# Rework of the filler matmuls that keep TensorE active in the `attention1` stage: their count, their places in the step and their PSUM targets

A Trainium2 kernel in raw Bass, reviewed for correctness before it was run.

## The reference

~~~python
import numpy as np
import jax
import jax.numpy as jnp
def _softmax(x, axis=-1):
    return jax.nn.softmax(x, axis=axis)
def _gelu(x):
    return jax.nn.gelu(x, approximate=True)
def _silu(x):
    return jax.nn.silu(x)
def _sigmoid(x):
    return jax.nn.sigmoid(x)
def _layernorm(x, axis=-1, eps=1e-05):
    m = jnp.mean(x, axis=axis, keepdims=True)
    v = jnp.var(x, axis=axis, keepdims=True)
    return (x - m) / jnp.sqrt(v + eps)
def _scatter_add(tgt, idx, src, axis=0):
    return tgt.at[idx].add(src)
def _segment_sum(src, seg, n):
    return jax.ops.segment_sum(src, seg, n)
kernel_name = 'mk_flamingo_gated_d2_seqx_r8_2f57c0'
def setup_inputs(seed: int=0):
    np.random.seed(seed)
    _w = jnp.asarray
    def _rec_inputs():
        import jax
        import jax.numpy as jnp
        _rk = jax.random.key(seed)
        x = -0.0003929 + 0.9999 * jax.random.normal(jax.random.fold_in(_rk, 1), (32, 64, 256), jnp.float32)
        _lenS = 64 - jax.random.randint(jax.random.fold_in(_rk, 7), (32,), 0, max(1, 64 // 4) + 1, jnp.int32)
        _lenS2 = 64 - jax.random.randint(jax.random.fold_in(_rk, 8), (32,), 0, max(1, 64 // 4) + 1, jnp.int32)
        _ctx_2048P = jax.random.normal(jax.random.fold_in(_rk, 11), (32, 16, 256), jnp.float32)
        _ctx_2048c = jax.random.dirichlet(jax.random.fold_in(_rk, 511), 0.3 * jnp.ones((16,), jnp.float32), (32, 64))
        _ctx_2048t = jnp.einsum('bsk,bkd->bsd', _ctx_2048c, _ctx_2048P)
        _ctx_2048t = _ctx_2048t * jax.lax.rsqrt(jnp.mean(jnp.square(_ctx_2048t)) + 1e-12) * 0.953939
        ctx_2048 = 2.81802e-05 + 1.00001 * (_ctx_2048t + 0.3 * jax.random.normal(jax.random.fold_in(_rk, 611), (32, 64, 256), jnp.float32))
        _g = jax.random.normal(jax.random.fold_in(_rk, 9001), (2, 2), jnp.float32)
        _g = jnp.sign(_g) * jnp.maximum(jnp.abs(_g), 1.0) + (_g == 0) * 1.0
        g_xattn = _g[0]
        g_ffn = _g[1]
        return (x, ctx_2048, g_xattn, g_ffn)
    x, ctx_2048, g_xattn, g_ffn = _rec_inputs()
    def _L0_xattn_setup():
        import jax, jax.numpy as jnp
        import numpy as np
        NUM_HEADS = 8
        def _proj(W, x):
            return jnp.einsum('oi,bin->bon', W, x)
        def _split_heads(x, h):
            B, D, N = x.shape
            return x.reshape(B, D, h, N // h).transpose(2, 0, 1, 3)
        def _mha(XQ, XK, XV, Wq, Wk, Wv, Wo):
            B, D, N = XQ.shape
            h = NUM_HEADS
            Nh = N // h
            q = _split_heads(_proj(Wq, XQ), h)
            k = _split_heads(_proj(Wk, XK), h)
            v = _split_heads(_proj(Wv, XV), h)
            scores = jnp.einsum('hbdn,hben->hbde', q, k) / jnp.sqrt(jnp.asarray(Nh, q.dtype))
            p = jax.nn.softmax(scores, axis=-1)
            out = jnp.einsum('hbde,hben->hbdn', p, v)
            attn_heads = out.transpose(1, 2, 0, 3).reshape(B, D, N)
            return _proj(Wo, XQ - attn_heads)
        key = jax.random.key(seed)
        ks = jax.random.split(key, 7)
        B, D, N = (16, 64, 256)
        sc = 1.0 / np.sqrt(D)
        return {'X_Query': jax.random.normal(ks[0], (B, D, N), jnp.float32), 'X_Key': jax.random.normal(ks[1], (B, D, N), jnp.float32), 'X_Value': jax.random.normal(ks[2], (B, D, N), jnp.float32), 'W_q': jax.random.normal(ks[3], (D, D), jnp.float32) * sc, 'W_k': jax.random.normal(ks[4], (D, D), jnp.float32) * sc, 'W_v': jax.random.normal(ks[5], (D, D), jnp.float32) * sc, 'W_o': jax.random.normal(ks[6], (D, D), jnp.float32) * sc}
    _L0_xattn_all = _L0_xattn_setup()
    _L0_xattn_in = {k: v for k, v in _L0_xattn_all.items() if k in ('W_q', 'W_k', 'W_v', 'W_o')}
    del _L0_xattn_all
    def _L0_ffn_setup():
        import jax, jax.numpy as jnp
        import numpy as np
        def _sparsify_2to4(h):
            B, S, I = h.shape
            g = h.reshape(B, S, I // 4, 4)
            a = jnp.abs(g)
            _, idx = jax.lax.top_k(a, 2)
            pos = jnp.arange(4)
            mask = (pos == idx[..., 0:1]) | (pos == idx[..., 1:2])
            return (g * mask.astype(g.dtype)).reshape(B, S, I)
        key = jax.random.key(seed)
        k1, k2, k3, k4 = jax.random.split(key, 4)
        B, S, H, I = (4, 256, 256, 1024)
        x = jax.random.normal(k1, (B, S, H), dtype=jnp.float32)
        w_gate = jax.random.normal(k2, (H, I), dtype=jnp.float32) / np.sqrt(H)
        w_up = jax.random.normal(k3, (H, I), dtype=jnp.float32) / np.sqrt(H)
        w_down = jax.random.normal(k4, (I, H), dtype=jnp.float32) / np.sqrt(I)
        return {'x': x, 'w_gate': w_gate, 'w_up': w_up, 'w_down': w_down}
    _L0_ffn_all = _L0_ffn_setup()
    _L0_ffn_in = {k: v for k, v in _L0_ffn_all.items() if k in ('w_gate', 'w_up', 'w_down')}
    del _L0_ffn_all
    def _L1_xattn_setup():
        import jax, jax.numpy as jnp
        import numpy as np
        N_HEAD = 8
        key = jax.random.key(seed)
        k1, k2, k3 = jax.random.split(key, 3)
        B, D, L = (4, 128, 256)
        q = jax.random.normal(k1, (B, D, L), dtype=jnp.float32)
        k = jax.random.normal(k2, (B, D, L), dtype=jnp.float32)
        v = jax.random.normal(k3, (B, D, L), dtype=jnp.float32)
        gamma = jnp.ones((), dtype=jnp.float32)
        return {'q': q, 'k': k, 'v': v, 'gamma': gamma}
    _L1_xattn_all = _L1_xattn_setup()
    _L1_xattn_in = {k: v for k, v in _L1_xattn_all.items() if k in ('gamma',)}
    del _L1_xattn_all
    def _L1_ffn_setup():
        import jax, jax.numpy as jnp
        import numpy as np
        E = 8
        TOP_K = 2
        D = 256
        DE = 176
        DS = 352
        B, S = (2, 256)
        key = jax.random.key(seed)
        ks = jax.random.split(key, 8)
        std = 0.02
        return {'x': jax.random.normal(ks[0], (B, S, D), jnp.float32), 'W_router': jax.random.normal(ks[1], (D, E), jnp.float32) * std, 'We_gate': jax.random.normal(ks[2], (E, D, DE), jnp.float32) * std, 'We_up': jax.random.normal(ks[3], (E, D, DE), jnp.float32) * std, 'We_down': jax.random.normal(ks[4], (E, DE, D), jnp.float32) * std, 'Ws_gate': jax.random.normal(ks[5], (D, DS), jnp.float32) * std, 'Ws_up': jax.random.normal(ks[6], (D, DS), jnp.float32) * std, 'Ws_down': jax.random.normal(ks[7], (DS, D), jnp.float32) * std}
    _L1_ffn_all = _L1_ffn_setup()
    _L1_ffn_in = {k: v for k, v in _L1_ffn_all.items() if k in ('W_router', 'We_gate', 'We_up', 'We_down', 'Ws_gate', 'Ws_up', 'Ws_down')}
    del _L1_ffn_all
    return {'x': x, 'ctx_2048': ctx_2048, 'g_xattn': g_xattn, 'g_ffn': g_ffn, 'L0_xattn_W_q': _L0_xattn_in['W_q'], 'L0_xattn_W_k': _L0_xattn_in['W_k'], 'L0_xattn_W_v': _L0_xattn_in['W_v'], 'L0_xattn_W_o': _L0_xattn_in['W_o'], 'L0_ffn_w_gate': _L0_ffn_in['w_gate'], 'L0_ffn_w_up': _L0_ffn_in['w_up'], 'L0_ffn_w_down': _L0_ffn_in['w_down'], 'L1_xattn_gamma': _L1_xattn_in['gamma'], 'L1_ffn_W_router': _L1_ffn_in['W_router'], 'L1_ffn_We_gate': _L1_ffn_in['We_gate'], 'L1_ffn_We_up': _L1_ffn_in['We_up'], 'L1_ffn_We_down': _L1_ffn_in['We_down'], 'L1_ffn_Ws_gate': _L1_ffn_in['Ws_gate'], 'L1_ffn_Ws_up': _L1_ffn_in['Ws_up'], 'L1_ffn_Ws_down': _L1_ffn_in['Ws_down']}
def reference(x, ctx_2048, g_xattn, g_ffn, L0_xattn_W_q, L0_xattn_W_k, L0_xattn_W_v, L0_xattn_W_o, L0_ffn_w_gate, L0_ffn_w_up, L0_ffn_w_down, L1_xattn_gamma, L1_ffn_W_router, L1_ffn_We_gate, L1_ffn_We_up, L1_ffn_We_down, L1_ffn_Ws_gate, L1_ffn_Ws_up, L1_ffn_Ws_down):
    import jax
    import jax.numpy as jnp
    def _L0_xattn_ref(X_Query, X_Key, X_Value, W_q, W_k, W_v, W_o):
        import jax, jax.numpy as jnp
        import numpy as np
        NUM_HEADS = 8
        def _proj(W, x):
            return jnp.einsum('oi,bin->bon', W, x)
        def _split_heads(x, h):
            B, D, N = x.shape
            return x.reshape(B, D, h, N // h).transpose(2, 0, 1, 3)
        def _mha(XQ, XK, XV, Wq, Wk, Wv, Wo):
            B, D, N = XQ.shape
            h = NUM_HEADS
            Nh = N // h
            q = _split_heads(_proj(Wq, XQ), h)
            k = _split_heads(_proj(Wk, XK), h)
            v = _split_heads(_proj(Wv, XV), h)
            scores = jnp.einsum('hbdn,hben->hbde', q, k) / jnp.sqrt(jnp.asarray(Nh, q.dtype))
            p = jax.nn.softmax(scores, axis=-1)
            out = jnp.einsum('hbde,hben->hbdn', p, v)
            attn_heads = out.transpose(1, 2, 0, 3).reshape(B, D, N)
            return _proj(Wo, XQ - attn_heads)
        return _mha(X_Query, X_Key, X_Value, W_q, W_k, W_v, W_o)
    def _L0_ffn_ref(x, w_gate, w_up, w_down):
        import jax, jax.numpy as jnp
        import numpy as np
        def _sparsify_2to4(h):
            B, S, I = h.shape
            g = h.reshape(B, S, I // 4, 4)
            a = jnp.abs(g)
            _, idx = jax.lax.top_k(a, 2)
            pos = jnp.arange(4)
            mask = (pos == idx[..., 0:1]) | (pos == idx[..., 1:2])
            return (g * mask.astype(g.dtype)).reshape(B, S, I)
        h = jax.nn.silu(jnp.einsum('bsh,hi->bsi', x, w_gate)) * jnp.einsum('bsh,hi->bsi', x, w_up)
        h_sparse = _sparsify_2to4(h)
        return jnp.einsum('bsi,ih->bsh', h_sparse, w_down)
    def _L1_xattn_ref(q, k, v, gamma):
        import jax, jax.numpy as jnp
        import numpy as np
        N_HEAD = 8
        B, Dq, Lq = q.shape
        Dv, Lk = (v.shape[-2], v.shape[-1])
        h = N_HEAD
        dq = Dq // h
        dv = Dv // h
        qh = q.reshape(B, h, dq, Lq)
        kh = k.reshape(B, h, dq, Lk)
        vh = v.reshape(B, h, dv, Lk)
        scale = 1.0 / jnp.sqrt(jnp.asarray(dq, dtype=q.dtype))
        qk = jnp.einsum('bhdq,bhdl->bhql', qh, kh) * scale
        sm = jax.nn.softmax(qk, axis=-1)
        ret = jnp.einsum('bhql,bhdl->bhdq', sm, vh)
        ret = ret.reshape(B, Dv, Lq)
        return gamma * ret
    def _L1_ffn_ref(x, W_router, We_gate, We_up, We_down, Ws_gate, Ws_up, Ws_down):
        import jax, jax.numpy as jnp
        import numpy as np
        E = 8
        TOP_K = 2
        D = 256
        DE = 176
        DS = 352
        B, S = (2, 256)
        b, s, d = x.shape
        shared = jax.nn.silu(x @ Ws_gate) * (x @ Ws_up) @ Ws_down
        scores = jax.nn.softmax(x @ W_router, axis=-1)
        topk_vals, topk_idx = jax.lax.top_k(scores, TOP_K)
        onehot = jax.nn.one_hot(topk_idx, E, dtype=x.dtype)
        combine = jnp.einsum('bsk,bske->bse', topk_vals, onehot)
        combine = combine.reshape(b * s, E)
        xf = x.reshape(b * s, d)
        h = jax.nn.silu(jnp.einsum('td,edh->eth', xf, We_gate)) * jnp.einsum('td,edh->eth', xf, We_up)
        y_all = jnp.einsum('eth,ehd->etd', h, We_down)
        routed = jnp.einsum('etd,te->td', y_all, combine)
        return routed.reshape(b, s, d) + shared
    x = x + jnp.tanh(g_xattn[0]) * _L0_xattn_ref(_layernorm(x, axis=-1), ctx_2048, ctx_2048, L0_xattn_W_q, L0_xattn_W_k, L0_xattn_W_v, L0_xattn_W_o)
    x = x + jnp.tanh(g_ffn[0]) * _L0_ffn_ref(_layernorm(x, axis=-1), L0_ffn_w_gate, L0_ffn_w_up, L0_ffn_w_down)
    x = x + jnp.tanh(g_xattn[1]) * _L1_xattn_ref(_layernorm(x, axis=-1), ctx_2048, ctx_2048, L1_xattn_gamma)
    x = x + jnp.tanh(g_ffn[1]) * _L1_ffn_ref(_layernorm(x, axis=-1), L1_ffn_W_router, L1_ffn_We_gate, L1_ffn_We_up, L1_ffn_We_down, L1_ffn_Ws_gate, L1_ffn_Ws_up, L1_ffn_Ws_down)
    return x
_drawn_inputs = setup_inputs
def setup_inputs(seed=0):
    import zlib
    import numpy as np
    out = dict(_drawn_inputs(seed))
    spreads = {'g_ffn': (-1.0, 0.6)}
    factors = {'L1_ffn_W_router': 8.0,
     'L1_ffn_We_gate': 8.0,
     'L1_ffn_We_up': 8.0,
     'L1_ffn_We_down': 8.0,
     'L1_ffn_Ws_gate': 3.687,
     'L1_ffn_Ws_up': 3.653,
     'L1_ffn_Ws_down': 3.652}
    for name, (base, spread) in spreads.items():
        noise = np.random.default_rng([zlib.crc32(name.encode()), seed]).standard_normal(out[name].shape)
        drawn = base * np.exp(spread * noise) if base else spread * noise
        out[name] = jnp.asarray(drawn.astype(out[name].dtype))
    for name, factor in factors.items():
        out[name] = (out[name] * factor).astype(out[name].dtype)
    return out
~~~

## The kernel before

This version passed the check below.

Parts that the change does not touch are left out, as marked.

~~~python
from contextlib import ExitStack
import concourse.bass as bass
from concourse import mybir
F32 = mybir.dt.float32
F32R = mybir.dt.float32r
I32 = mybir.dt.int32
BF16 = mybir.dt.bfloat16
ACT = mybir.ActivationFunctionType
ALU = mybir.AluOpType
AX_X = mybir.AxisListType.X
P = 128
BATCH, SEQ, D = 32, 64, 256
TOK = BATCH * SEQ
TILES = TOK // P
DC = D // P
EPS = 1e-5
H0 = 8
N0 = D // H0
SCALE0 = float(N0) ** -0.5
H1 = 8
D1 = SEQ // H1
SCALE1 = float(D1) ** -0.5
UNITS = P // D1
QUADS = UNITS // 4
QROWS = 3 * D1
UROWS = 32
KROWS = QROWS + 1
HALF = UNITS // 2
GT = 4
GN = GT * P
GROUPS = TILES // GT
XT = TILES + 1
EARLY, LATE = slice(0, TILES - GT), slice(TILES - GT, XT)
# ... lines 34 to 36 left out
E, DE, DS = 8, 176, 352
TOP = 2
DEB = DE - P
DUP = 64
SHC = -(-DS // P)
LASTM = DS - (SHC - 1) * P
PARTS = 2
PT = TILES // PARTS
PART_TILES = (TOP * TOK // PARTS + E * (P - 1)) // P
TILES1 = PARTS * PART_TILES
PAIRS1 = TILES1 // 2
class Step:
# ... lines 49 to 52 left out
    def plus(self, k):
        q, slot = divmod(self.slot + k, self.unroll)
        return Step(self.rnd + q, slot, self.unroll)
    def inside(self, count):
        return not self.known or 0 <= self.n < count
def run_steps(eng, body, count, lag, unroll, head=0):
    head = max(head, -(-lag // unroll))
    tail = count // unroll
    for n in range(head * unroll):
        body(Step(n // unroll, n % unroll, unroll))
    with eng.Fori(head, tail) as r:
        for slot in range(unroll):
            body(Step(r, slot, unroll))
    for n in range(tail * unroll, count + lag):
        body(Step(n // unroll, n % unroll, unroll))
def after(eng, sem, step, per=1, k=None):
# ... lines 69 to 91 left out
MEMBERS = (0, 3, 1, 2)
LAST = Step(GROUPS - 1, 0, 1)
# ... lines 94 to 154 left out
class Operands:
# ... lines 156 to 160 left out
    def add_slot(self, sb):
        n = len(self.q)
        self.q.append(sb(f"qop{n}", [P, QUADS, D], F32R))
        self.k.append(sb(f"kop{n}", [P, QUADS, D], F32R))
    def clear(self, pool, slot):
        pool.memset(raw(self.k[slot][:]), 1.0).then_inc(self.cleared, 1)
    def load_k(self, sp, d, t, h):
        quads = slice(2 * h, 2 * h + 2)
        rows = d["kop"].rearrange("t (g v) r n -> t v r g n", g=QUADS)
        for v in range(4):
            src = rows[t.n, v] if t.known else rows[bass.ds(t.n, 1), v].rearrange("o r g n -> (o r) g n")
# ... lines 172 to 204 left out
def attention0(nc, sem, keep, d):
    x_all, norm, ident, gates = keep["x_all"], keep["norm"], keep["ident"], keep["gates"]
    sel_out, sel_den = keep["sel_out"], keep["sel_den"]
    with ExitStack() as ctx:
        def sb(name, shape, dt):
            return ctx.enter_context(nc.sbuf_tensor(name, shape, dt))
        banks = [ctx.enter_context(nc.psum_tensor(f"a0_bank{i}", [P, 512], F32)) for i in range(8)]
        qk_ps, v_ps, s_ps = banks[0:2], banks[2], banks[3:5]
        pt_ps, o_ps, proj_ps = banks[5], banks[6], banks[7]
        w_raw = sb("w_raw", [P, 5, P], F32)
# ... lines 215 to 251 left out
        def _(sp):
# ... lines 253 to 264 left out
            def step(s):
# ... lines 266 to 278 left out
                if t.inside(TILES):
                    after(sp, khi_ready, t)
                    after(sp, klo_ready, t)
                    rows = d["kop"].rearrange("t u r n -> t r u n")
                    rows = rows[t.n] if t.known else rows[bass.ds(t.n, 1)].rearrange("o r u n -> (o r) u n")
                    for part, src in enumerate((k_hi, k_lo, k_hi)):
# ... lines 285 to 383 left out
        def _(pe):
# ... lines 385 to 390 left out
            def step(s):
                t, u = s.plus(-1), s.plus(-2)
                if s.inside(TILES):
# ... lines 394 to 397 left out
                    for m, src in ((0, xn), (1, ctx_t)):
                        for c in range(DC):
                            o = (2 * m + c) * P
                            mm = pe.matmul(qk_ps[s.slot][:, o:o + P], lhsT=src[:, s.slot, c * P:(c + 1) * P], rhs=w_t[:, m],
                                           start=True, stop=True)
                    mm.then_inc(qk_done, 1)
                    after(pe, v_ready, s.plus(-1))
                    after(pe, v_odd_ready, s.plus(-1))
                    for b in range(2):
                        mm = pe.matmul(v_ps[:, b * D:(b + 1) * D], lhsT=w_t[:, 3 + b], rhs=ctx_t[:, s.slot], start=True, stop=True)
                    mm.then_inc(v_done, 1)
                if t.inside(TILES):
# ... lines 410 to 414 left out
                if s.inside(TILES):
# ... lines 416 to 418 left out
                    for c in range(DC):
                        for b in range(2):
                            mm = pe.matmul(s_ps[s.slot][b * SEQ:(b + 1) * SEQ, c * D:(c + 1) * D],
                                           lhsT=q_t[:, s.slot, c, b * SEQ:(b + 1) * SEQ],
                                           rhs=k_m[:, s.slot, c, b].rearrange("p h e -> p (h e)"),
                                           start=True, stop=True, tile_position=(0, b * SEQ))
                    mm.then_inc(score_done, 1)
                if t.inside(TILES):
# ... lines 427 to 430 left out
                    for hp in range(4):
                        for b in range(2):
                            mm = pe.matmul(o_ps[b * SEQ:(b + 1) * SEQ, hp * SEQ:(hp + 1) * SEQ],
                                           lhsT=p_t[:, t.slot, hp * P + b * SEQ:hp * P + (b + 1) * SEQ],
                                           rhs=v_m[:, t.slot, b, hp].rearrange("p h n -> p (h n)"),
                                           start=True, stop=True, tile_position=(0, b * SEQ))
                    mm.then_inc(o_done, 1)
                if u.inside(TILES):
                    after(pe, mix_ready, u)
                    after(pe, x_ready, u.plus(-1))
                    pe.matmul(proj_ps[:, 0:D], lhsT=w_t[:, 2], rhs=mix[:, u.slot], start=True, stop=True).then_inc(proj_done, 1)
            run_steps(pe, step, TILES, 2, 2)
        @block.vector
        def _(dve):
# ... lines 445 to 456 left out
            def step(s):
# ... lines 458 to 469 left out
                if s.inside(TILES):
                    normalise(n)
                    after(dve, score_done, s)
                    dve.tensor_reduce(smax[:, s.slot], s_ps[s.slot][:].rearrange("p (h e) -> p h e", h=H0), AX_X, ALU.max).then_inc(smax_ready, 1)
                    after(dve, smax_ready, s)
                    after(dve, prob_ready, s.plus(-2))
                    dve.tensor_tensor(shifted[:, s.slot].rearrange("p (h e) -> p h e", h=H0),
                                      s_ps[s.slot][:].rearrange("p (h e) -> p h e", h=H0),
                                      smax[:, s.slot].unsqueeze(2).to_broadcast([P, H0, SEQ]), ALU.subtract).then_inc(shift_ready, 1)
                if s.known and s.n == 2:
# ... lines 480 to 514 left out
def feed_forward0(nc, sem, keep, d, stale):
    x_all, norm, ident, gates = keep["x_all"], keep["norm"], keep["ident"], keep["gates"]
    w, wd_raw, queries, operands = keep["w0"], keep["wd0_raw"], keep["q"], keep["operands"]
    with ExitStack() as ctx:
        def sb(name, shape, dt):
            return ctx.enter_context(nc.sbuf_tensor(name, shape, dt))
        def pair(name, shape):
            return sb(name + "_hi", shape, F32R), sb(name + "_lo", shape, F32R)
        banks = [ctx.enter_context(nc.psum_tensor(f"f0_bank{i}", [P, 512], F32)) for i in range(8)]
# ... lines 524 to 544 left out
        def _(pe):
# ... lines 546 to 565 left out
            def down(g, c):
# ... lines 567 to 572 left out
                for i, j in enumerate(MEMBERS):
                    pe.wait_ge(hs_ready, g.n * 8 + c * 4 + i + 1)
                    for k in range(GT):
                        cols = slice(k * P, (k + 1) * P)
                        mm = product3(pe, down_ps[k // 2][:, (k % 2) * D:(k % 2 + 1) * D],
                                      (hs[0][:, j, cols], hs[1][:, j, cols]), (wd[0][:, c, j], wd[1][:, c, j]),
                                      c == 0 and i == 0 and k % 2 == 0, c == QUAD0 - 1 and i == 3, skip_group_check=True)
                mm.then_inc(down_done, 1)
            def group(g):
# ... lines 582 to 675 left out
        def _(dve):
# ... lines 677 to 687 left out
            def compare(s, meanwhile):
# ... lines 689 to 695 left out
                dve.tensor_tensor(beat_c[:], mag[:, 0:4:2], mag[:, 1:4:2], ALU.is_ge).then_inc(beat_ready, 1)
            def count(s, between=None):
                def last_win():
                    dve.tensor_tensor(wins[:, 2], beat_a[:, 0], beat_b[:, 1], ALU.add).then_inc(wins_ready, 1)
# ... lines 700 to 732 left out
            def group(g):
                first = g.known and g.n == 0
                for c in range(2):
# ... lines 736 to 755 left out
                    else:
                        compare(s, (lambda: xt_low(g.plus(1))) if c == 1 else (lambda: None))
                    count(s, (lambda: keep_two(s, c, (0, 1))) if g is LAST and c == 1 else None)
            xt_low(Step(0, 0, 1))
            norm.vector(dve, LATE)
# ... lines 761 to 763 left out
            group(LAST)
            keep_two(2 * GROUPS - 1, 1, (2, 3))
            residual(Step(GROUPS - 1, 0, 1))
            dve.wait_ge(x_ready, TILES)
def attention1(nc, sem, keep, d):
    x_all, norm, ident, gates = keep["x_all"], keep["norm"], keep["ident"], keep["gates"]
    sel_out, sel_den = keep["sel_out"], keep["sel_den"]
    we, ws, wda, wdb, wds = keep["we"], keep["ws"], keep["wda"], keep["wdb"], keep["wds"]
    a, queries, operands = d["a"], keep["q"], keep["operands"]
    qop, kop, op_loaded = operands.q, operands.k, operands.loaded
    turned = keep["turned"]
    PAIRS = UNITS // 2
    FULL = DS // P
    with ExitStack() as ctx:
        def sb(name, shape, dt):
            return ctx.enter_context(nc.sbuf_tensor(name, shape, dt))
        s_ps = [ctx.enter_context(nc.psum_tensor(f"a1_s{i}", [P, 2, 512], F32)) for i in range(2)]
        st_ps = [ctx.enter_context(nc.psum_tensor(f"a1_st{i}", [P, 512], F32)) for i in range(2)]
        pv_ps = ctx.enter_context(nc.psum_tensor("a1_pv", [P, 512], F32))
        misc = ctx.enter_context(nc.psum_tensor("a1_misc", [P, 512], F32))
        operands.add_slot(sb)
        ctx_t = sb("a1_ctx", [P, 2, D], F32)
        vt = sb("a1_vt", [P, 2, DC, UNITS, 32], F32)
        smax = sb("a1_smax", [P, 2, UNITS, 2], F32)
        neg = sb("a1_neg", [P, 2, 2, HALF], F32R)
        neg_t = sb("a1_neg_t", [HALF, 2, D], F32)
        prob = sb("a1_prob", [P, 8, 2 * D], F32)
        pv = sb("a1_pv_sb", [P, 2, QUADS, D], F32)
        back = sb("a1_back", [P, 2, D], F32)
        rden = sb("a1_rden", [P, D], F32)
        att = sb("a1_att", [P, D], F32)
        vt_cleared, last_stats = sem("a1_vt_cleared"), sem("a1_last_stats")
        max_loaded = [[sem(f"a1_max_loaded{i}{h}") for i in range(2)] for h in range(2)]
        ctx_loaded = [sem(f"a1_ctx_loaded{i}") for i in range(2)]
        s_done, smax_ready, neg_ready, neg_done, neg_t_ready = (
            sem("a1_" + n) for n in ("s_done", "smax_ready", "neg_ready", "neg_done", "neg_t_ready"))
        st_done, prob_ready, pv_done, pv_ready = (sem("a1_" + n) for n in ("st_done", "prob_ready", "pv_done", "pv_ready"))
        vt_done, vt_ready, sel_done, back_ready, rden_ready, att_ready, x_ready, st_ready = (
            sem("a1_" + n) for n in ("vt_done", "vt_ready", "sel_done", "back_ready", "rden_ready", "att_ready", "x_ready", "st_ready"))
        BORROWED = 5
        ws_raw = prob[:, BORROWED:].rearrange("p u n -> p (u n)")[:, 0:2 * DC * DS].rearrange("p (m c i) -> p m c i", m=2, c=DC)
        wsd_raw = turned.plain[:].rearrange("p c n -> p (c n)")[:, 0:SHC * D].rearrange("p (c n) -> p c n", n=D)
        we_raw = sb("we_raw", [P, 2, DC, DE], F32)
        wed_raw = sb("wed_raw", [P, 2, D], F32)
        ws_loaded, shared_hi, shared_lo = sem("ws_loaded"), sem("shared_hi"), sem("shared_lo")
        we_loaded, wed_loaded = [sem("we_loaded0"), sem("we_loaded1")], [sem("wed_loaded0"), sem("wed_loaded1")]
        half_split = sem("a1_half_split")
        split_hi, split_lo = sem("a1_split_hi"), sem("a1_split_lo")
        block = ctx.enter_context(nc.Block())
        LAG = 3
        FILL = 18
        EVERY = 4
        FIRST = Step(0, 0, 1)
        first_xn = vt[:, (TILES - 2) % 2].rearrange("p c u n -> p (c u n)").rearrange("p (k n) -> p k n", k=GT)
        shared = [(ws_raw, ws[0][:], ws[1][:]),
                  (wsd_raw[:, 0:FULL], wds[0][:, 0:FULL], wds[1][:, 0:FULL]),
                  (wsd_raw[0:LASTM, FULL], wds[0][0:LASTM, FULL], wds[1][0:LASTM, FULL])]
        def prepared_here(m):
            return not m.known or 2 <= m.n < TILES
        def expert(tensor, e):
            if isinstance(e, int):
                return tensor[:, :, e]
            return tensor[:, :, bass.ds(e, 1)].rearrange("p c o n -> p (c o) n")
        def high_pieces(n):
            cols = slice(n.slot * DE, (n.slot + 1) * DE)
            down = wda[0] if n.slot == 0 else wdb
            return [(expert(we[0], n.rnd)[:, :, cols], we_raw[:, n.slot]), (at(down, n.rnd), wed_raw[:, n.slot])]
        def low_pieces(n):
            cols = slice(n.slot * DE, (n.slot + 1) * DE)
            lo, hi = expert(we[1], n.rnd)[:, :, cols], expert(we[0], n.rnd)[:, :, cols]
            if n.slot == 0:
                return [(lo, we_raw[:, 0], hi), (at(wda[1], n.rnd), wed_raw[:, 0], at(wda[0], n.rnd))]
            rows = wdb[DUP:P]
            halves = [(lo[:, c], we_raw[:, 1, c], hi[:, c]) for c in range(DC)]
            return [halves[0], (at(rows, n.rnd), wed_raw[DUP:P, 1], at(rows, n.rnd)), halves[1]]
        def opposite(u):
            return u ^ 2
        @block.sync
        def _(sp):
            def load_shared():
                for m, name in enumerate(("L1_ffn_Ws_gate", "L1_ffn_Ws_up")):
                    sp.dma_start(ws_raw[:, m], a[name].rearrange("(c p) j -> p c j", p=P)).then_inc(ws_loaded, 16)
                down = a["L1_ffn_Ws_down"]
                sp.dma_start(wsd_raw[:, 0:FULL], down[0:FULL * P].rearrange("(c p) n -> p c n", p=P)).then_inc(ws_loaded, 16)
                sp.dma_start(wsd_raw[0:LASTM, FULL], down[FULL * P:DS]).then_inc(ws_loaded, 16)
            def load_pieces(n):
                after(sp, split_lo, n.plus(-2))
                src = a[("L1_ffn_We_gate", "L1_ffn_We_up")[n.slot]].rearrange("e (c p) j -> p e c j", p=P)
                src = src[:, n.rnd] if n.known else src[:, bass.ds(n.rnd, 1)].rearrange("p o c j -> p (o c) j")
                sp.dma_start(we_raw[:, n.slot], src).then_inc(we_loaded[n.slot], 16)
                src = dram_at(a["L1_ffn_We_down"], n.rnd)
                if n.slot == 0:
                    sp.dma_start(wed_raw[:, 0], src[0:P]).then_inc(wed_loaded[0], 16)
                else:
                    if n.known and n.rnd == 0:
                        sp.wait_ge(vt_cleared, 2)
                    for r in (0, DUP):
                        sp.dma_start(wed_raw[r:r + DEB, 1], src[P:DE]).then_inc(wed_loaded[1], 16)
            def maxima(t, h):
                if not t.inside(TILES):
                    return
                after(sp, neg_t_ready, t, 2, h + 1)
                sp.dma_start(raw(qop[t.slot][QROWS:P:UROWS, 2 * h:2 * h + 2]), neg_t[:, h]).then_inc(max_loaded[h][t.slot], 16)
# ... lines 867 to 939 left out
        def _(act):
            norm.scalar(act, LATE)
            act.wait_ge(norm.steps, norm.rooted)
            def step(s):
                v, t, o = s.plus(-1), s.plus(-2), s.plus(-3)
                def maxima_copied(w_, h):
                    if w_.inside(TILES):
                        after(act, neg_done, w_, 2, h + 1)
                        after_dma(act, max_loaded[h], w_.plus(-1))
                        act.activation(neg_t[:, h], misc[0:HALF, 0:D], ACT.Copy).then_inc(neg_t_ready, 1)
                def weighted(w_, q):
                    if w_.inside(TILES):
# ... lines 952 to 956 left out
                for u in range(UNITS):
# ... lines 958 to 978 left out
                    if u == 9 and o.inside(TILES):
                        after(act, sel_done, o)
                        after(act, att_ready, o.plus(-1))
                        act.activation(back[:].rearrange("p m n -> p (m n)"), misc[:], ACT.Copy).then_inc(back_ready, 1)
                    if u == 11:
                        maxima_copied(v, 0)
                    if u == 14 and v.inside(TILES):
                        after(act, vt_done, v)
                        act.activation(vt[:, v.slot, :, :, 0:D1], misc[:, 0:D].rearrange("p (c u r) -> p c u r", c=DC, r=D1),
                                       ACT.Identity, scale=gates[:, 1:2]).then_inc(vt_ready, 1)
                    if u in (7, 11, 15):
                        weighted(t, (u - 7) // 4)
            run_steps(act, step, TILES, LAG, 2)
            act.wait_ge(shared_lo, len(shared))
            for dc in range(DC):
                turned.copy(act, FIRST, dc, s_ps[0][:, dc])
            turned.high(act, FIRST)
        @block.tensor
        def _(pe):
            def step(s):
                v, t, o = s.plus(-1), s.plus(-2), s.plus(-3)
                def turn(w_, h, before):
                    if w_.inside(TILES):
                        after(pe, neg_ready, w_, 2, h + 1)
                        before()
                        for q in range(2):
                            mm = pe.transpose(misc[0:HALF, q * P:(q + 1) * P], raw(neg[:, h, q]), ident[:])
                        mm.then_inc(neg_done, 1)
                def products(w_, q, c):
                    if not w_.inside(TILES):
                        return
                    if c == 0:
                        after(pe, prob_ready, w_, UNITS, 4 * q + 4)
                        after(pe, vt_ready, w_)
                        if q:
                            after(pe, pv_ready, w_, QUADS, q)
                        else:
                            after(pe, pv_ready, w_.plus(-1), QUADS)
                    for v4 in range(4):
                        u = 4 * q + v4
                        mm = pe.matmul(pv_ps[v4 * 32:(v4 + 1) * 32, 0:D], lhsT=vt[:, w_.slot, c, u],
                                       rhs=prob[:, u % 8, c * D:(c + 1) * D], start=(c == 0), stop=(c == DC - 1),
                                       tile_position=(0, v4 * 32))
                    if c == DC - 1:
                        mm.then_inc(pv_done, 1)
                def selected(w_, m):
                    if not w_.inside(TILES):
                        return
                    if m == 0:
                        after(pe, pv_ready, w_, QUADS)
                        if t.inside(TILES):
                            after(pe, neg_t_ready, t, 2)
                    for q in range(QUADS):
                        mm = pe.matmul(misc[q * 32:(q + 1) * 32, m * D:(m + 1) * D], lhsT=(sel_out, sel_den)[m][:],
                                       rhs=pv[:, w_.slot, q], start=True, stop=True, tile_position=(0, q * 32))
                    if m == 1:
                        mm.then_inc(sel_done, 1)
                def keep_active(count):
                    for c in range(count):
                        pe.matmul(pv_ps[:], lhsT=kop[0][:, c % QUADS, 0:P], rhs=kop[0][:, 0:2].rearrange("p g n -> p (g n)"),
                                  start=True, stop=True)
                def spare(u):
                    pe.matmul(s_ps[j % 2][:, 0], lhsT=kop[v.slot][:, u // 4, 0:P],
                              rhs=kop[v.slot][:, u // 8 * 2:u // 8 * 2 + 2].rearrange("p g n -> p (g n)"), start=True, stop=True)
                for u in range(UNITS):
                    j, k = divmod(u, 2)
                    if t.known and t.n == 0 and u == 4:
                        keep_active(FILL)
                    if t.inside(TILES):
                        if u % HALF == 0:
                            after_dma(pe, max_loaded[u // HALF], t)
                        if u >= 2:
                            after(pe, prob_ready, t, UNITS, u - 1)
                        else:
                            after(pe, prob_ready, t.plus(-1), UNITS, UNITS - 1 + u)
                    if v.inside(TILES):
                        if u % HALF == 0:
                            after_dma(pe, op_loaded[u // HALF], v, 8)
                        if k == 0 and j >= 2:
                            after(pe, smax_ready, v, PAIRS, j - 1)
                        elif k == 0:
                            after(pe, smax_ready, v.plus(-1), PAIRS, PAIRS - 1 + j)
                    if v.inside(TILES) and t.inside(TILES) and u % EVERY == 0:
                        spare(u)
                    for c in range(DC):
                        if t.inside(TILES):
                            strip = slice(u % 4 * UROWS, u % 4 * UROWS + KROWS)
                            st = pe.matmul(st_ps[u % 2][:, c * D:(c + 1) * D], lhsT=kop[t.slot][strip, u // 4, c * P:(c + 1) * P],
                                           rhs=qop[t.slot][strip, u // 4], start=True, stop=True, tile_position=(u % 4 * UROWS, 0))
                        if v.inside(TILES):
                            w = opposite(u)
                            strip = slice(w % 4 * UROWS, w % 4 * UROWS + QROWS)
                            sm = pe.matmul(s_ps[j % 2][:, k, c * D:(c + 1) * D], lhsT=qop[v.slot][strip, w // 4, c * P:(c + 1) * P],
                                           rhs=kop[v.slot][strip, w // 4], start=True, stop=True, tile_position=(w % 4 * UROWS, 0))
                    if t.inside(TILES):
                        st.then_inc(st_done, 1)
                    if v.inside(TILES) and k == 1:
                        sm.then_inc(s_done, 1)
                    if u == 2:
                        turn(t, 1, lambda: after(pe, vt_ready, t))
                    if u in (1, 3):
                        products(o, 3, u // 2)
                    if u % 2 and u > 3:
                        products(t, u // 4 - 1, u % 4 // 2)
                    if u in (6, 8):
                        selected(o, u // 2 - 3)
                    if u == 11:
                        def before():
                            after(pe, neg_t_ready, t, 2)
                            after(pe, back_ready, o)
                        turn(v, 0, before)
                    if u == 14 and v.inside(TILES):
                        after_dma(pe, ctx_loaded, v)
                        after(pe, neg_t_ready, v, 2, 1)
                        if v.known and v.n == 0:
                            pe.wait_ge(vt_cleared, 2)
                        for c in range(DC):
                            mm = pe.transpose(misc[:, c * P:(c + 1) * P], ctx_t[:, v.slot, c * P:(c + 1) * P], ident[:])
                        mm.then_inc(vt_done, 1)
            run_steps(pe, step, TILES, LAG, 2)
            pe.wait_ge(turned.xn_ready, 1)
            pe.wait_ge(smax_ready, TILES * PAIRS)
            for dc in range(DC):
                turned.transpose(pe, first_xn, dc, s_ps[0][:, dc], ident)
        @block.vector
        def _(dve):
            for t in range(TILES - GT, TILES):
                dve.bn_stats(norm.stats[:, t], x_all[:, t]).then_inc(last_stats, 1)
            dve.wait_ge(last_stats, GT)
            norm.vector(dve, LATE)
            def step(s):
                v, t, o, p = s.plus(-1), s.plus(-2), s.plus(-3), s.plus(-4)
                def negated(w_, h):
                    if not w_.inside(TILES):
                        return
                    src = smax[:, w_.slot, 8 * h:8 * h + 8].rearrange("p (g v) q -> p q v g", g=2)
                    after(dve, smax_ready, w_, PAIRS, 4 * h + 4)
                    after(dve, neg_done, w_.plus(-1), 2, h + 1)
                    dve.tensor_scalar(neg[:, h].rearrange("p q (v g) -> p q v g", g=2), src, -1.0, None, ALU.mult).then_inc(neg_ready, 1)
                negated(t, 1)
                if s.known and s.n == TILES + LAG - 1:
                    dve.wait_ge(st_ready, EARLY.stop)
                    norm.vector(dve, EARLY)
                    dve.wait_ge(pv_done, (TILES - 1) * QUADS)
                    for k in range(GT):
                        op = norm.apply(dve, first_xn[:, k], x_all, k)
                    op.then_inc(turned.xn_ready, 1)
                for j in range(PAIRS):
                    if j == 4:
                        negated(v, 0)
                    if v.inside(TILES):
                        after(dve, s_done, v, PAIRS, j + 1)
                        dve.tensor_reduce(smax[:, v.slot, opposite(2 * j):opposite(2 * j) + 2].rearrange("p u q -> p (u q)"),
                                          s_ps[j % 2][:].rearrange("p u (q n) -> p (u q) n", q=2), AX_X, ALU.max).then_inc(smax_ready, 1)
                    if j in (5, 6) and o.inside(TILES):
                        cols = slice((j - 5) * P, (j - 4) * P)
                        after(dve, back_ready, o)
                        after(dve, att_ready, o.plus(-1))
                        dve.reciprocal(rden[:, cols], back[:, 1, cols]).then_inc(rden_ready, 1)
                    if j == 1 and s.known and s.n == TILES + LAG:
                        turned.low(dve, FIRST)
                    if j == 1 and p.inside(TILES):
                        after(dve, x_ready, p)
                        dve.bn_stats(at(norm.stats, p.n), at(x_all, p.n)).then_inc(st_ready, 1)
            run_steps(dve, step, TILES, LAG + 1, 2)
            dve.wait_ge(st_ready, TILES)
def mixture1(nc, sem, keep, d):
    x_all, norm, ident, gates = keep["x_all"], keep["norm"], keep["ident"], keep["gates"]
    ws, wds, we, wda, wdb = keep["ws"], keep["wds"], keep["we"], keep["wda"], keep["wdb"]
    a, turned = d["a"], keep["turned"]
    with ExitStack() as ctx:
        def sb(name, shape, dt):
            return ctx.enter_context(nc.sbuf_tensor(name, shape, dt))
        def pair(name, shape):
            return sb(name + "_hi", shape, F32R), sb(name + "_lo", shape, F32R)
        gu_ps = [ctx.enter_context(nc.psum_tensor(f"m_gu{i}", [P, 2, 512], F32)) for i in range(2)]
        xt_ps, ht_ps = (ctx.enter_context(nc.psum_tensor(f"m_{n}", [P, 512], F32)) for n in ("xt_ps", "ht_ps"))
        y_ps = [ctx.enter_context(nc.psum_tensor(f"m_y{i}", [P, 512], F32)) for i in range(2)]
        g_ps, u_ps, misc = [gu_ps[0][:, 0], gu_ps[0][:, 1]], gu_ps[1][:, 0], gu_ps[1][:, 1]
        tp_ps, down_ps = [xt_ps, ht_ps], y_ps
        wr = sb("m_wr", [P, DC, E], F32)
# ... lines 1160 to 1164 left out
        XS = 4
# ... lines 1166 to 1175 left out
        experts_t = sb("m_experts", [1, TILES1], I32)
        logit, expo, score, key, spare = (sb("m_" + n, [P, TILES, E], F32) for n in ("logit", "expo", "score", "key", "spare"))
        top = sb("m_top", [P, TILES], F32)
        esum = sb("m_esum", [P, TILES], F32)
# ... lines 1180 to 1218 left out
        HEAD = PARTS // 2 * SHC * GROUPS // PARTS
        N = GROUPS * SHC
        CHAIN = 17
        TABLE = 12
        LOGITS = TILES * E
        PLACES = (PT + 1) * E
        LAST_FIRST = (PART_TILES - 1) // 2
# ... lines 1226 to 1260 left out
        def _(pe):
# ... lines 1262 to 1269 left out
            def router(g):
# ... lines 1271 to 1277 left out
                for k in range(GT):
                    t = g * GT + k
                    for dc in range(DC):
                        mm = pe.matmul(misc[:, t * E:(t + 1) * E], lhsT=plain[:, dc, k * P:(k + 1) * P], rhs=wr[:, dc],
                                       start=(dc == 0), stop=(dc == DC - 1))
                mm.then_inc(logit_done, 1)
            def places(b):
                pe.wait_ge(taken_ready, b + 1)
                if b == 0:
                    pe.wait_ge(consts, 4)
                out = misc[:, place_cols(b)]
                flat = taken[:, b].rearrange("p t e -> p (t e)")
                pe.matmul(out, lhsT=before[:], rhs=flat[:, E:E + PLACES], start=True, stop=False, skip_group_check=True)
                for shift in range(PT, 0, -1):
                    begin = shift * E if shift > 1 else 0
                    source = begin - (shift - 1) * E
                    mm = pe.matmul(out[:, begin:], lhsT=every[:], rhs=flat[:, source:source + PLACES - begin],
                                   start=False, stop=(shift == 1), skip_group_check=True)
                mm.then_inc(place_done, 1)
            def shared_hidden(n):
# ... lines 1298 to 1315 left out
            def shared_down(n):
# ... lines 1317 to 1323 left out
                for k in range(GT):
                    cols = slice(k * P, (k + 1) * P)
                    mm = product3(pe, down_ps[k // 2][:, (k % 2) * D:(k % 2 + 1) * D],
                                  [t[0:r, n % 2, cols] for t in hs], [t[0:r, c] for t in wds],
                                  c == 0 and k % 2 == 0, c == SHC - 1, skip_group_check=True)
                mm.then_inc(chunk_done, 1)
            router(0)
# ... lines 1331 to 1390 left out
            def down(p):
# ... lines 1392 to 1396 left out
                for j in range(2):
# ... lines 1398 to 1402 left out
                    wb = at(wdb, e)
                    pe.matmul(out, lhsT=hi, rhs=whi, start=(j == 0), stop=False, skip_group_check=True)
                    pe.matmul(out, lhsT=hi, rhs=wlo, start=False, stop=False, skip_group_check=True)
                    pe.matmul(out, lhsT=lo, rhs=whi, start=False, stop=False, skip_group_check=True)
                    pe.matmul(out, lhsT=hi_b, rhs=wb, start=False, stop=False, skip_group_check=True)
                    mm = pe.matmul(out, lhsT=lo_b, rhs=wb, start=False, stop=True, skip_group_check=True)
                mm.then_inc(y_done, 1)
            for s in range(PAIRS1 + 3):
# ... lines 1411 to 1546 left out
        def _(dve):
# ... lines 1548 to 1588 left out
            def logits(b):
# ... lines 1590 to 1592 left out
                dve.wait_ge(logit_done, sl.stop // GT)
                stage(b, 1, dve.tensor_copy(logit[:, sl].rearrange("p t e -> p (t e)"), misc[:, sl.start * E:sl.stop * E]))
                stage(b, 2, dve.tensor_reduce(top[:, sl], logit[:, sl], AX_X, ALU.max))
                stage(b, 3, dve.tensor_tensor(logit[:, sl], logit[:, sl], wide(top[:, sl]), ALU.subtract))
            def choices(b):
# ... lines 1598 to 1606 left out
                stage(b, 11, dve.tensor_tensor(chosen[:, 0, sl], over_tiles(ranks), wide(first[:, sl]), ALU.is_equal))
                stage(b, 12, dve.scalar_tensor_tensor(spare[:, sl], chosen[:, 0, sl], -2.0, score[:, sl], ALU.mult, ALU.add))
                stage(b, 13, dve.tensor_reduce(mix[:, 1, sl], spare[:, sl], AX_X, ALU.max))
                stage(b, 14, dve.tensor_tensor(key[:, sl], spare[:, sl], wide(mix[:, 1, sl]), ALU.is_equal))
                stage(b, 15, dve.tensor_tensor(key[:, sl], key[:, sl], over_tiles(ranks), ALU.mult))
                stage(b, 16, dve.tensor_reduce(first[:, sl], key[:, sl], AX_X, ALU.max))
# ... lines 1613 to 1617 left out
            def slots(b):
                sl = tiles_in(b)
                counted = misc[:, place_cols(b)]
                dve.wait_ge(place_done, b + 1)
                if b == 0:
# ... lines 1623 to 1709 left out
def flamingo(nc, a, out):
    d = {
# ... lines 1712 to 1716 left out
        "kop": nc.dram_tensor("kop_rows", (TILES, UNITS, QROWS, D), F32).ap(),
        "qop": nc.dram_tensor("qop_rows", (2, UNITS, QROWS, D), F32).ap(),
        "sorted": [nc.dram_tensor(f"sorted_rows{b}", (PART_TILES * P, D), F32).ap() for b in range(PARTS)],
        "mixed": [nc.dram_tensor(f"expert_rows{b}", (PART_TILES * P, D), F32).ap() for b in range(PARTS)],
# ... lines 1721 to 1723 left out
    with ExitStack() as ctx:
        def sb(name, shape, dt):
            return ctx.enter_context(nc.sbuf_tensor(name, shape, dt))
        def sem(name):
            return ctx.enter_context(nc.semaphore(name))
# ... lines 1729 to 1739 left out
        with ExitStack() as early:
            keep["w0_raw"] = early.enter_context(nc.sbuf_tensor("w0_raw", [P, 2, DC, I0], F32))
            keep["wd0_raw"] = early.enter_context(nc.sbuf_tensor("wd0_raw", [P, QUAD0, 4, D], F32))
            keep["w0"] = [early.enter_context(nc.sbuf_tensor(n, [P, 2, DC, 4, I0 // 4], F32R)) for n in ("w0_hi", "w0_lo")]
            keep["w0_loaded"] = [sem("w0_loaded0"), sem("w0_loaded1")]
            keep["wd0_loaded"] = sem("wd0_loaded")
            keep["f0_xn"] = early.enter_context(nc.sbuf_tensor("f0_xn", [P, GT, D], F32))
            keep["f0_xn_ready"] = sem("f0_xn_ready")
            with ExitStack() as first_stage:
                stale = []
                def stage_sem(name):
                    stale.append(first_stage.enter_context(nc.semaphore(name)))
# ... lines 1752 to 1762 left out
_INS = ['x', 'ctx_2048', 'g_xattn', 'g_ffn', 'L0_xattn_W_q', 'L0_xattn_W_k', 'L0_xattn_W_v', 'L0_xattn_W_o',
        'L0_ffn_w_gate', 'L0_ffn_w_up', 'L0_ffn_w_down', 'L1_xattn_gamma', 'L1_ffn_W_router', 'L1_ffn_We_gate',
        'L1_ffn_We_up', 'L1_ffn_We_down', 'L1_ffn_Ws_gate', 'L1_ffn_Ws_up', 'L1_ffn_Ws_down']
def kernel(**inputs):
# ... lines 1767 to 1772 left out
    for name in _INS:
# ... lines 1774 to 1777 left out
        args[name] = nc.dram_tensor(f"in_{name}", a.shape, _mybir.dt.from_np(a.dtype), kind="ExternalInput").ap()
    out = nc.dram_tensor("out_x", (BATCH, SEQ, D), F32, kind="ExternalOutput").ap()
# ... lines 1780 to 1783 left out
~~~

## The change

The filler matmuls keep TensorE busy, so that its clock stays high while it waits for the other engines. Four 512-column fillers per step into the score banks become one at `u == SPARE`. Pairs of 256-column fillers are added after each group of transposes into `misc`. They go to columns `D:2*D`, which the transposes do not use, so they need no new waits and their results are never read.

~~~diff
--- before.py
+++ after.py
@@ -811,9 +811,9 @@
         split_hi, split_lo = sem("a1_split_hi"), sem("a1_split_lo")
         block = ctx.enter_context(nc.Block())
         LAG = 3
         FILL = 18
-        EVERY = 4
+        SPARE = 6
         FIRST = Step(0, 0, 1)
         first_xn = vt[:, (TILES - 2) % 2].rearrange("p c u n -> p (c u n)").rearrange("p (k n) -> p k n", k=GT)
         shared = [(ws_raw, ws[0][:], ws[1][:]),
                   (wsd_raw[:, 0:FULL], wds[0][:, 0:FULL], wds[1][:, 0:FULL]),
@@ -1036,11 +1036,16 @@
                 def keep_active(count):
                     for c in range(count):
                         pe.matmul(pv_ps[:], lhsT=kop[0][:, c % QUADS, 0:P], rhs=kop[0][:, 0:2].rearrange("p g n -> p (g n)"),
                                   start=True, stop=True)
-                def spare(u):
-                    pe.matmul(s_ps[j % 2][:, 0], lhsT=kop[v.slot][:, u // 4, 0:P],
-                              rhs=kop[v.slot][:, u // 8 * 2:u // 8 * 2 + 2].rearrange("p g n -> p (g n)"), start=True, stop=True)
+                def spare(count=2):
+                    if v.inside(TILES) and t.inside(TILES):
+                        for g in range(count):
+                            pe.matmul(misc[:, D:2 * D], lhsT=kop[v.slot][:, g % 2, 0:P], rhs=kop[v.slot][:, g % 2], start=True, stop=True)
+                def spare_scores():
+                    if v.inside(TILES) and t.inside(TILES):
+                        pe.matmul(s_ps[j % 2][:, 0], lhsT=kop[v.slot][:, 0, 0:P],
+                                  rhs=kop[v.slot][:, 0:2].rearrange("p g n -> p (g n)"), start=True, stop=True)
                 for u in range(UNITS):
                     j, k = divmod(u, 2)
                     if t.known and t.n == 0 and u == 4:
                         keep_active(FILL)
@@ -1057,10 +1062,10 @@
                         if k == 0 and j >= 2:
                             after(pe, smax_ready, v, PAIRS, j - 1)
                         elif k == 0:
                             after(pe, smax_ready, v.plus(-1), PAIRS, PAIRS - 1 + j)
-                    if v.inside(TILES) and t.inside(TILES) and u % EVERY == 0:
-                        spare(u)
+                    if u == SPARE:
+                        spare_scores()
                     for c in range(DC):
                         if t.inside(TILES):
                             strip = slice(u % 4 * UROWS, u % 4 * UROWS + KROWS)
                             st = pe.matmul(st_ps[u % 2][:, c * D:(c + 1) * D], lhsT=kop[t.slot][strip, u // 4, c * P:(c + 1) * P],
@@ -1075,8 +1080,9 @@
                     if v.inside(TILES) and k == 1:
                         sm.then_inc(s_done, 1)
                     if u == 2:
                         turn(t, 1, lambda: after(pe, vt_ready, t))
+                        spare()
                     if u in (1, 3):
                         products(o, 3, u // 2)
                     if u % 2 and u > 3:
                         products(t, u // 4 - 1, u % 4 // 2)
@@ -1086,16 +1092,18 @@
                         def before():
                             after(pe, neg_t_ready, t, 2)
                             after(pe, back_ready, o)
                         turn(v, 0, before)
+                        spare()
                     if u == 14 and v.inside(TILES):
                         after_dma(pe, ctx_loaded, v)
                         after(pe, neg_t_ready, v, 2, 1)
                         if v.known and v.n == 0:
                             pe.wait_ge(vt_cleared, 2)
                         for c in range(DC):
                             mm = pe.transpose(misc[:, c * P:(c + 1) * P], ctx_t[:, v.slot, c * P:(c + 1) * P], ident[:])
                         mm.then_inc(vt_done, 1)
+                        spare()
             run_steps(pe, step, TILES, LAG, 2)
             pe.wait_ge(turned.xn_ready, 1)
             pe.wait_ge(smax_ready, TILES * PAIRS)
             for dc in range(DC):
~~~

## The check

The check is the build for the chip, then a run in the instruction-level simulator with its race detector on. The run must end, and the outputs must be finite and agree with the reference within bounds. The ways it can end:

A. it passes
B. a data race: two accesses to the same memory (SBUF, PSUM or DRAM) that nothing orders, a PSUM bank conflict among them
C. a semaphore race: a wait that different increments can meet, or an increment or clear that is not ordered with a wait and can change what the wait sees
D. deadlock or hang: instructions wait on each other for ever, whether the build finds the cycle, the simulator stops, or the run times out
E. NaN or inf turns up in an output or on the way
F. wrong values: finite, but they differ from the reference by more than the check allows
G. a read of memory that was never written or still holds another tile's data, or an access out of bounds
H. the build refuses the kernel: no space, an operand or instruction that the hardware rules do not allow, or a check of the builder such as low-precision accumulation
I. the chip stops the program with an error

## The review, before the run

**1. `misc`, the least trusted place.** `misc` is `[P, 512]` F32. That is 2 KiB per partition, so exactly one PSUM bank.

Writers on TensorE are `turn` (`misc[0:HALF, 0:D]`), `selected` (both halves), the ctx transposes (`misc[:, c * P:(c + 1) * P]`, columns 0 to 255) and now `spare` (`misc[:, D:2 * D]`, all 128 partitions). ScalarE is the reader. It makes the copy to `neg_t`, the whole-bank copy to `back`, and the scaled copy to `vt`.

By bytes, `spare` is ordered. The only reader of columns 256 to 511 is the `back` copy.
- At u = 2, the previous step's `turn(v, 0, before)` already waited for the last `back_ready`.
- At u = 11, `before()` waits `back_ready` for `o`.
- At u = 14, no `selected` has run since that wait.
- `selected(o, 1)` rewrites those columns after the u = 2 filler, on the same engine.

By bank it is not ordered. At u = 11, `mm.then_inc(neg_done, 1)` releases ScalarE to run `act.activation(neg_t[:, h], misc[0:HALF, 0:D], ACT.Copy)`. TensorE goes straight on to `spare()` with no wait, writing the same bank on all four quadrants. The read covers partitions 0 to 7, which lie in quadrant 0.

No edge runs either way. ScalarE waits only for `neg_done` and an older `max_loaded`, and the filler increments nothing. The unit's `st_done` was raised before the turn, so a ScalarE wait on it does not cover the filler either. TensorE's next wait on `neg_t_ready` comes at u = 14, after the filler.

u = 14 is wider. `mm.then_inc(vt_done, 1)` releases the `vt` copy of `misc[:, 0:D]` on all 128 partitions, and two 256-column matmuls follow at once into the other half of the bank. TensorE waits for `vt_ready` only at u = 2 of the next step. The filler after `turn(t, 1, ...)` at u = 2 has the same shape, since `neg_t_ready` for that half is awaited only at `selected(o, 0)`, u = 6.

The Trainium skill's PSUM page says a TensorE write and a ScalarE read on one bank and quadrant collide even at disjoint columns, and that guarding must be by bank. With `v` and `t` both inside, this happens three times per step, first with `t.n == 0`.

The older code respected this everywhere shown. Its per-step fillers went into `s_ps[j % 2]` behind the `smax_ready` wait. `products` uses only columns 0 to 255 of `pv_ps` and waits for `pv_ready` before each reuse.

**2. `spare_scores`, safe.** At u = 6, j = 3 and k = 0, so the `smax_ready` wait for `j - 1 = 2` has passed. The reduce of pair 1, the last reader of `s_ps[1]`, is done. The real score matmuls follow with `start=True`.

**3. `kop[v.slot]` reads, safe.** Quads 0 and 1 are covered by the `op_loaded[0]` wait at u = 0. Tile `v` needs the same rows next step as `t`, so a reload must already come after these reads. The old filler also read all 128 partitions, so padding rows are no new risk.

**4. Semaphore counts, safe.** No increment or wait is added or removed. `neg_done`, `vt_done` and `s_done` stay on the same instructions, so no deadlock or ambiguous wait is added.

**5. Written-bits and values, safe.** A filler with `start=True` clears the bits of the whole bank, not the data. Every group in `misc` is a single start/stop matmul or a transpose, so no partial sum is lost. Filler results are finite and never consumed.

**6. Shapes and build, safe.** Output and rhs are 256 columns, lhsT is 128 by 128, and the operands are F32R as before. The output stays in one bank. `j` is set before `spare_scores()` runs, and no memory is added.

The open point is whether the detector judges PSUM by bank or by byte. By byte, this version passes.

Chances: A 0.17, B 0.76, C 0.01, D 0.01, E 0.01, F 0.01, G 0.01, H 0.01, I 0.01.

Forecast: B

## The result

The version failed with a data race.

~~~text
PsumBankConflict: PSUM bank conflict (core 0): Activation READ(a1_misc) and the earlier PE WRITE(a1_misc) both use PSUM bank 7, partitions 0-31, and nothing orders them: the earlier instruction is PE instruction #1225 and engine Activation is only synchronized with PE instructions through #1223. Two engines may not access one 2048-byte PSUM bank within the same 32-partition quadrant at the same time, reads included and whether or not their bytes overlap (here partitions 0-127 on PE and 0-7 on Activation): the bank is one single-ported RAM per partition and the hardware does not arbitrate. On trn2 the NEFF runs to completion and NRT reports TRAINIUM_NC_ERROR_TYPE_PSUM_COLLISION (NRT_EXEC_COMPLETED_WITH_ERR, code 1004), a colliding read can return corrupted data and a colliding Activation or DVE write is mostly dropped; measured for every pairing of a PE write, an Activation read or write and a DVE read or write in one block, clean across quadrants and across banks. Order the two with a semaphore wait, or put them on different banks. (neuron-cc's scheduler fences such pairs, in a pass concourse does not run; Tile serializes the accesses to each PSUM bank.)
Prior Instruction I-3951 :  PE Matmult out=[dt.float32@a1_misc_set+256:[[512, 128], [1, 256]]] in=[dt.float32r@kop1_set+256:[[1024, 128], [1, 256]], dt.float32r@kop1_set+256:[[1024, 128], [1, 128]]] start_tensor_calc=True stop_tensor_calc=True tile_size=(128, 128) tile_position=(0, 0) 
Current Instruction I-3280 : ACT Activation wait:S[a1_neg_done]>=2 out=[dt.float32@a1_neg_t_set+256:[[512, 8], [1, 256]]] in=[dt.float32@a1_misc_set:[[512, 8], [1, 256]], 0, 1, 0] func=ActivationFunctionType.Copy  update:S[a1_neg_t_ready]++1
~~~

## The repair

A later version passed the same check. Against the failing version:

~~~diff
--- before.py
+++ after.py
@@ -1074,41 +1074,43 @@
                             w = opposite(u)
                             strip = slice(w % 4 * UROWS, w % 4 * UROWS + QROWS)
                             sm = pe.matmul(s_ps[j % 2][:, k, c * D:(c + 1) * D], lhsT=qop[v.slot][strip, w // 4, c * P:(c + 1) * P],
                                            rhs=kop[v.slot][strip, w // 4], start=True, stop=True, tile_position=(w % 4 * UROWS, 0))
                     if t.inside(TILES):
                         st.then_inc(st_done, 1)
                     if v.inside(TILES) and k == 1:
                         sm.then_inc(s_done, 1)
                     if u == 2:
-                        turn(t, 1, lambda: after(pe, vt_ready, t))
-                        spare()
+                        def before():
+                            after(pe, vt_ready, t)
+                            spare()
+                        turn(t, 1, before)
                     if u in (1, 3):
                         products(o, 3, u // 2)
                     if u % 2 and u > 3:
                         products(t, u // 4 - 1, u % 4 // 2)
                     if u in (6, 8):
                         selected(o, u // 2 - 3)
                     if u == 11:
                         def before():
                             after(pe, neg_t_ready, t, 2)
                             after(pe, back_ready, o)
+                            spare()
                         turn(v, 0, before)
-                        spare()
                     if u == 14 and v.inside(TILES):
                         after_dma(pe, ctx_loaded, v)
                         after(pe, neg_t_ready, v, 2, 1)
                         if v.known and v.n == 0:
                             pe.wait_ge(vt_cleared, 2)
+                        spare()
                         for c in range(DC):
                             mm = pe.transpose(misc[:, c * P:(c + 1) * P], ctx_t[:, v.slot, c * P:(c + 1) * P], ident[:])
                         mm.then_inc(vt_done, 1)
-                        spare()
             run_steps(pe, step, TILES, LAG, 2)
             pe.wait_ge(turned.xn_ready, 1)
             pe.wait_ge(smax_ready, TILES * PAIRS)
             for dc in range(DC):
                 turned.transpose(pe, first_xn, dc, s_ps[0][:, dc], ident)
         @block.vector
         def _(dve):
             for t in range(TILES - GT, TILES):
                 dve.bn_stats(norm.stats[:, t], x_all[:, t]).then_inc(last_stats, 1)
~~~

## Which parts matter

Each of these was run through the same check:

- the repair without its part at lines 1102 to 1102 (from `for c in range(DC):`) of the failing version: passed the check
- only the part of the repair at lines 1083 to 1084 (from `turn(t, 1, lambda: after(pe, vt_ready, t))`) of the failing version: failed with a data race, as before
- only the part of the repair at lines 1095 to 1096 (from `turn(v, 0, before)`) of the failing version: failed with a data race, as before
- only the part of the repair at lines 1102 to 1102 (from `for c in range(DC):`) of the failing version: failed with a data race, as before
- only the part of the repair at lines 1105 to 1105 (from `spare()`) of the failing version: failed with a data race, as before
- the repair without its part at lines 1083 to 1084 (from `turn(t, 1, lambda: after(pe, vt_ready, t))`) of the failing version: failed with a data race, as before

## Why

**The fault.** The fillers in `spare()` write `misc[:, D:2 * D]` on all 128 partitions. `misc` is `[P, 512]` F32, which is 2048 bytes per partition, so it is one PSUM bank. Columns 256 to 511 are therefore in the same bank as the columns 0 to 255 that ScalarE copies out.

In the failing version each call stands after a group of transposes whose last instruction has already raised its semaphore:

- at `u == 2`, after `turn(t, 1, ...)`, which ends in `mm.then_inc(neg_done, 1)`;
- at `u == 11`, after `turn(v, 0, before)`, with the same ending;
- at `u == 14`, after `mm.then_inc(vt_done, 1)`.

That increment releases ScalarE to read the bank. TensorE meanwhile goes straight on to write it, with no wait in between.

**The message.** The prior instruction writes `a1_misc_set+256` and reads `kop1_set+256`. That is the filler with `g = 1`, `kop[1][:, 1]`, the second of its pair. ScalarE "is only synchronized with PE instructions through #1223", and the filler is #1225. This fits #1223 as the last transpose, which raises `neg_done`, and #1224 and #1225 as the two fillers. The read covers partitions 0 to 7 and the write 0 to 127, so they meet in quadrant 0.

**Which call was caught** can be read from the message. These fillers first run at `s.n == 2`, where `t.n` is 0 and `v.n` is 1, which agrees with `kop1`. The wait `S[a1_neg_done]>=2` fits half 1 of tile 0, hence the call at `u == 2`. The printed destination `a1_neg_t_set+256` is `neg_t[:, 1]`, which is half 1 as well. The body of `after` and some ScalarE lines are left out. The mechanism is the same for the other two calls.

**The repair.** It moves each filler in front of the transposes, behind waits that are already there. Two things then order it:

- Earlier ScalarE reads are finished. At `u == 2` the `vt_ready` wait has passed, at `u == 11` the `neg_t_ready` and `back_ready` waits, and at `u == 14` the `neg_t_ready` wait.
- The next ScalarE read of the bank waits for `neg_done` or `vt_done`, raised by a transpose that follows the filler on TensorE, where matmuls complete in program order.

This is a cure: the accesses are now ordered, and no check is silenced.

**What the runs decide.**

- Leaving out the move at `u == 2` still fails, so that call races by itself and its move is necessary.
- None of the four parts run alone is enough.
- The `spare()` added before the transposes at line 1102 is not needed. It only restores a filler at that place, and the repair passes without it.
- No run leaves out only the move at `u == 11` or only the removal at line 1105. That each is necessary follows from the code alone (not run).
- `spare_scores`, which goes to `s_ps`, is unchanged in the passing version and has nothing to do with the fault.

## On a chip

Yes, it can do harm. The Trainium skill's page "PSUM — Partial Sum Buffer" reports that a TensorE write and a ScalarE read in one bank and quadrant raise `PSUM_COLLISION` even at disjoint columns, and that the colliding read mostly returns wrong data. By the code, such data would enter `neg_t` and `vt`, which feed the attention; whether the two overlap in a given run depends on timing that nothing shown measures.

## The review in hindsight

The review was right. The step that decided it was sizing `misc` as exactly one bank, keeping "By bytes, `spare` is ordered" apart from "By bank it is not ordered", and then noting that `mm.then_inc(neg_done, 1)` releases ScalarE while "TensorE goes straight on to `spare()` with no wait". It even named quadrant 0 and partitions 0 to 7, as the tool did.

It found all three places and said the conflict comes first with `t.n == 0`. It left open whether the detector judges by bank or by byte; the message settles that with "whether or not their bytes overlap".

One detail is inexact. For the call at `u == 2` it says `neg_t_ready` is awaited "only at `selected(o, 0)`, u = 6". At `s.n == 2` the tile `o` is not inside, so `selected` returns before its waits. The next TensorE wait on `neg_t_ready` is then the one in `before()` at `u == 11`. This changes nothing in the conclusion, because the filler runs before either wait.

## What to carry to other kernels

When extra matmuls are added to keep TensorE active, check their PSUM target by bank and 32-partition quadrant: free columns in a bank that another engine reads are not free. Look at which side of the semaphore increment they stand on. A write placed after the increment that releases a reader of its bank and quadrant races with that reader unless a wait for the end of the read comes first. For a write placed before the increment, as in this repair, check that it also stands behind waits for every earlier reader of the bank, and that its `start=True` clears no open accumulation group's written-bits.
